# A change to a kernel

A Trainium2 kernel in raw Bass. Each change is traced through the code before it is run; then its result is given, and at the end why.

## The inputs

From the reference program:

~~~python
kernel_name = 'mk_conv_attn_hybrid_d2_conv_nchw256_r4_12e807'
~~~

The reference program's inputs, by name, type and shape:

~~~text
x: float32 [4, 64, 16, 16]
L0_conv_w1: float32 [16, 64]
L0_conv_gamma: float32 [16]
L0_conv_beta: float32 [16]
L0_conv_mean: float32 [16]
L0_conv_var: float32 [16]
L0_conv_w2: float32 [196, 16]
L0_conv_b2: float32 [196]
L0_conv_wp: float32 [64, 64]
L1_attn_Wq: float32 [64, 512]
L1_attn_Wk: float32 [64, 512]
L1_attn_Wv: float32 [64, 512]
L1_attn_Wo: float32 [512, 64]
L1_ffn_Wr: float32 [64, 8]
L1_ffn_br: float32 [8]
L1_ffn_W1: float32 [8, 64, 128]
L1_ffn_b1: float32 [8, 128]
L1_ffn_W2: float32 [8, 128, 64]
L1_ffn_b2: float32 [8, 64]
L1_ffn_gamma: float32 [64]
L1_ffn_beta: float32 [64]
~~~

## The kernel

This version passes the check below. Parts that the changes do not touch are left out, as marked.

~~~python
from contextlib import ExitStack
import concourse.bass as bass
from concourse import mybir
F32 = mybir.dt.float32
BF16 = mybir.dt.bfloat16
U32 = mybir.dt.uint32
ALU = mybir.AluOpType
ACT = mybir.ActivationFunctionType
AX = mybir.AxisListType
P = 128
B, C, H, W = 4, 64, 16, 16
HW = H * W
BH = B // 2
TOK = P
NS = HW // TOK
NT = BH * NS * 2
NQ = BH * NS
K = 7
PAD = K // 2
GC = 16
G = C // GC
CR = C // 4
QUAD = 32
GPAIR = QUAD // GC
HP = H // 2
WINR = K + 1
TAP0 = 2 * W - 1
TAPS = TAP0 + P + 1
EDGES = [*range(PAD), *range(W - PAD, W)]
# ... lines 30 to 35 left out
HEADS = 8
# ... lines 37 to 41 left out
BANK = 512
NBANK = 8
# ... lines 44 to 46 left out
C_ID, C_BLK, C_MEAN = 0, P, 2 * P
C_ROW = C_MEAN + 1
C_HALF = C_ROW + C
C_SIGN = C_HALF + B
C_OFFS = C_SIGN + B * TOPK
C_OWN = C_OFFS + B * TOPK
# ... lines 53 to 73 stand in the diff
        if name in SHARED:
            home[name] = home[SHARED[name]]
        else:
# ... lines 77 to 81 left out
HOME, EARLIER = homes()
FIRST = [(t, k, l) for t in range(BH) for k in range(TOPK) for l in range(2)]
def reads_until(j):
    return sum(1 for _, r in CHUNKS[:j + 1] if r == CHUNKS[j][1])
def build(nc, d, out):
    with ExitStack() as ctx:
        def sb(name, shape, dt=F32):
            return ctx.enter_context(nc.sbuf_tensor(name, shape, dt))
        def sem(name):
            return ctx.enter_context(nc.semaphore(name))
        consts = sb("consts", [P, C_END])
        ident = consts[:, C_ID:C_ID + P]
        blk = consts[:, C_BLK:C_BLK + P]
# ... lines 95 to 99 left out
        group = front[:, F_GROUP:F_GROUP + P]
        own = consts[:, C_OWN:C_OWN + 2 * GPAIR]
        meanw = consts[:, C_MEAN:C_MEAN + 1]
# ... lines 103 to 109 stand in the diff
        bn_t = sb("bn_t", [P, 7])
        w2r = sb("w2r", [P, G * K * K])
        w2a = sb("w2a", [P, G * K * K], BF16)
# ... lines 113 to 115 left out
        wpg = sb("wpg", [P, GPAIR, 2, C])
        wpx = sb("wpx", [P, GPAIR, 2, C])
        cen = sb("cen", [P, P])
# ... lines 119 to 125 stand in the diff
        br = sb("br", [1, EXP])
        fw1 = sb("fw1", [P, EXP, FF])
        fw2 = sb("fw2", [P, EXP, C])
# ... lines 129 to 132 left out
        xp = sb("xp", [P, BH, H + 2 * PAD, W])
# ... lines 134 to 138 left out
        taps = sb("taps", [P, G, 1 + len(EDGES), TAPS], BF16)
# ... lines 140 to 144 left out
        dsb = sb("dsb", [P, NQ, GPAIR, P])
        t = sb("t", [P, NT, C])
        tq = sb("tq", [P, NT, C])
        ss = sb("ss", [P, NT])
        ev = sb("ev", [P, NT])
        evr = sb("evr", [P, NT])
# ... lines 151 to 171 stand in the diff
        t2 = sb("t2", [P, NT, C])
        t2T = sb("t2T", [P, BH, HW])
        f = sb("f", [P, NT, C])
        fT = sb("fT", [P, BH, HW])
# ... lines 176 to 196 left out
        norms = {k: (sb(k + "_st", [P, NT, 6]), sb(k + "_mv", [P, NT, 2]), sb(k + "_sd", [P, NT]), sb(k + "_nb", [P, NQ])) for k in "efn"}
        ps = ctx.enter_context(nc.psum_tensor("ps", [P, NBANK, BANK], F32))
        def bank(name):
            return ps[:, HOME[name], :]
        written = sem("psum_written")
        read_v = sem("psum_read_by_vector")
        read_a = sem("psum_read_by_scalar")
        read_o = sem("psum_sums_read_by_scalar")
# ... lines 205 to 223 stand in the diff
        def involution_reads(eng, copy, names, read):
            for name in names:
                wait_chunk(eng, name)
                src = bank(name)
                i = int(name[1:])
                if name[0] == "x":
                    t_, q = divmod(4 * i, HP)
                    copy(xw[:, t_, q:q + 4, :], src).then_inc(read, 1)
# ... lines 232 to 235 left out
        def read_product(eng, copy, i, read):
            wait_chunk(eng, f"d{i}")
            copy(dsb[:, i, :, :].rearrange("p g (h w) -> p g h w", h=8),
                 bank(f"d{i}")[:, 0:2 * P].rearrange("p (h g w) -> p g h w", h=8, g=GPAIR)).then_inc(read, 1)
# ... lines 240 to 243 left out
        def first_layer(eng, b, copied, bias):
# ... lines 245 to 247 left out
            for k in range(TOPK):
                eng.tensor_copy(w1s[r, t_, k, :].unsqueeze(1), fw1[r, bass.ds(mine[k], 1), :]).then_inc(copied, 1)
            if l:
                eng.wait_ge(copied, TOPK * (t_ + 1))
            for k in range(TOPK):
                eng.tensor_copy(b1s[:, b, k:k + 1], fb1T[:, bass.ds(mine[k], 1)]).then_inc(bias, 1)
            return mine
        def second_layer(eng, b, mine, scaled):
            for k in range(TOPK):
                eng.tensor_scalar(w2s[:, b, k, :].unsqueeze(1), fw2[:, bass.ds(mine[k], 1), :], gate[:, b, k:k + 1], None, ALU.mult).then_inc(scaled, 1)
        def edge_taps(copy, v, done):
# ... lines 259 to 261 left out
            dst = taps[:, :, v, at:at + K * W].rearrange("p g (i j) -> p g i j", j=W)[:, :, :, lo:hi]
            copy(dst, w2c[:, :, :, lo:hi]).then_inc(done, 1)
        def high_half(ap):
            return ap.bitcast(BF16).rearrange("p (n two) -> p n two", two=2)[:, :, 1]
        @block.sync
        def _(sp):
            sp.dma_start(front[:, :], d["front"]).then_inc(dma["front"], 16)
            sp.dma_start(w2r[:, :], d["w2r"]).then_inc(dma["w2"], 16)
            sp.dma_start(x[:, :, :], d["x"].rearrange("(t u) c h w -> (u c) t (h w)", t=BH)).then_inc(dma["x"], 16)
            sp.dma_start(wpg[:, :, :, :], d["wpg"]).then_inc(dma["wp"], 16)
# ... lines 272 to 280 stand in the diff
            for l in range(2):
                sp.dma_start(gb[l * C:(l + 1) * C, 0:1], d["L1_ffn_gamma"].rearrange("(c o) -> c o", o=1)).then_inc(dma["gb"], 16)
                sp.dma_start(gb[l * C:(l + 1) * C, 1:2], d["L1_ffn_beta"].rearrange("(c o) -> c o", o=1)).then_inc(dma["gb"], 16)
            for l in range(2):
                sp.dma_start(fw1[l * C:(l + 1) * C, :, :], d["L1_ffn_W1"].rearrange("e c f -> c e f")).then_inc(dma["w_ffn"], 16)
            sp.dma_start(fw2[:, :, :], d["L1_ffn_W2"].rearrange("e f j -> f e j")).then_inc(dma["w_ffn"], 16)
            for i in range(BH):
                sp.wait_ge(made["result"], i + 1)
                sp.dma_start(out.rearrange("(t u) c h w -> (u c) t (h w)", t=BH)[:, i, :], res[:, i, :]).then_inc(stored, 16)
            sp.wait_ge(stored, 16 * BH)
        @block.gpsimd
        def _(pool):
            def zero(ap, name):
                return pool.memset(ap, 0.0).then_inc(const[name], 1)
# ... lines 295 to 302 stand in the diff
            pool.dma_start(fb2[:, :, :], d["L1_ffn_b2"].rearrange("(o e) j -> o e j", o=1).broadcast_to([P, EXP, C])).then_inc(dma["fb2"], 16)
            pool.wait_ge(made["tap_parts"], 1)
# ... lines 305 to 331 stand in the diff
            pool.wait_ge(dma["w_ffn"], 48)
            pool.wait_ge(dma["fb1"], 16)
            pool.wait_ge(made["choice"], 1)
            chosen = {}
            for i, b in enumerate((1, 3)):
                chosen[b] = first_layer(pool, b, made["w1s_g"], made["b1s_g"])
                pool.wait_ge(made["b1s_g"], TOPK * (i + 1))
            for i, b in enumerate((1, 3)):
                for k in range(TOPK):
                    pool.tensor_copy(w2c_g[:, i, k, :].unsqueeze(1), fw2[:, bass.ds(chosen[b][k], 1), :]).then_inc(made["w2c_g"], 1)
            wait_read(pool, "gates")
            pool.wait_ge(made["w2c_g"], 2 * TOPK)
            for i, b in enumerate((1, 3)):
                pool.tensor_tensor(w2s[:, b, :, :], w2c_g[:, i, :, :], gate[:, b, :].unsqueeze(2).to_broadcast([P, TOPK, C]), ALU.mult).then_inc(made["w2s_g"], 1)
            pool.wait_ge(dma["fb2"], 16)
            pool.wait_ge(made["f"], NQ)
            pool.wait_ge(made["f_g"], NQ)
            for i in range(BH):
                b = 2 * i + 1
                for k in range(TOPK):
                    pool.tensor_copy(b2t[:, k, :].unsqueeze(1), fb2[:, bass.ds(chosen[b][k], 1), :]).then_inc(made["bias_parts"], 1)
                pool.wait_ge(made["bias_parts"], (TOPK + 1) * i + TOPK)
                pool.tensor_tensor(b2t[:, :, :], b2t[:, :, :], gate[:, b, :].unsqueeze(2).to_broadcast([P, TOPK, C]), ALU.mult).then_inc(made["bias_parts"], 1)
# ... lines 355 to 358 left out
                pool.tensor_tensor(fb[:, 4 * i:4 * i + 4, :].rearrange("p (s l) c -> p s (l c)", s=NS), f[:, 4 * i:4 * i + 4, :].rearrange("p (s l) c -> p s (l c)", s=NS),
                                   b2s[:, 2 * i:2 * i + 2, :].rearrange("p l c -> p (l c)").unsqueeze(1).to_broadcast([P, NS, P]), ALU.add).then_inc(made["residual_bias"], 1)
        @block.scalar
        def _(act):
# ... lines 363 to 365 left out
            def copy(dst, src):
                return act.activation(dst, src, ACT.Copy)
            def root(k, i):
                _, mv, sd, _ = norms[k]
                act.wait_ge(made[k + "_var"], i + 1)
                act.activation(sd[:, 2 * i:2 * i + 2], mv[:, 2 * i:2 * i + 2, 1], ACT.Sqrt, bias=eps[:, :]).then_inc(made[k + "_std"], 1)
            def apply(k, dst, src, i):
                _, _, sd, nb = norms[k]
# ... lines 374 to 384 left out
            def scale_input(i, j):
                act.wait_ge(made["e_inverse"], i + 1)
                act.activation(ts[:, j, :], t[:, j, :], ACT.Copy, scale=evr[:, j:j + 1]).then_inc(made["scaled_by_scalar"], 1)
            def read_output(i):
                act.wait_ge(made["attn_out"], i + 1)
                copy(t2[:, 2 * i:2 * i + 2, :], bank(f"o{i}")[:, 0:P]).then_inc(read_o, 1)
            act.wait_ge(const["eps"], 1)
            act.wait_ge(dma["front"], 16)
            act.activation(bn_t[:, 0:1], bnv[:, 3:4], ACT.Sqrt, bias=eps[:, :]).then_inc(made["bn_std"], 1)
            act.wait_ge(made["channel_moments"], 1)
            act.activation(gd[:, 0:1], gmv[:, 1:2], ACT.Sqrt, bias=eps[:, :]).then_inc(made["group_deviations"], 1)
            act.wait_ge(dma["w2"], 16)
            copy(w2a[:, :], w2r[:, :]).then_inc(made["w2_first"], 1)
            act.wait_ge(made["w2_rest"], 1)
            copy(w2b[:, :], w2d[:, :]).then_inc(made["w2_second"], 1)
            act.wait_ge(made["bn_scale_shift"], 1)
            wait_chunk(act, "y")
            act.activation(yf[:, :, :, :], bank("y").rearrange("p (o v) -> p o v", v=P)[:, 0, :].rearrange("p (q r w) -> p w r q", r=2, w=WB), ACT.Relu,
                           bias=bn_t[:, 5:6], scale=bn_t[:, 6:7]).then_inc(read_a, 1)
            act.wait_ge(made["tap_parts"], 1)
            act.wait_ge(const["taps"], 2)
            for v in (3, 4, 6):
                edge_taps(copy, v, made["taps"])
            involution_reads(act, copy, [c for c, r in CHUNKS[INDEX["x0"]:INDEX["x3"] + 1] if r == "A"], read_a)
            act.wait_ge(dma["wp"], 16)
            act.activation(wpx[:, :, :, :], wpg[:, :, :, :], ACT.Copy, scale=-1.0 / C, accum_out=wpm[:, 0:1]).then_inc(made["projection_means"], 1)
            involution_reads(act, copy, [c for c, r in CHUNKS[INDEX["w0"]:INDEX["w7"] + 1] if r == "A"], read_a)
            read_product(act, copy, 0, read_a)
            sum_squares(0)
            read_product(act, copy, 2, read_a)
            center_input(0)
# ... lines 416 to 448 stand in the diff
            copy(m[C:, :, 1, :], bank("m")[C:, BANK - BH * C:].rearrange("p (t j) -> p t j", t=BH)).then_inc(made["m_read_by_scalar"], 1)
            for i in range(NQ):
                read_output(i)
# ... lines 452 to 454 left out
            apply("f", f, t2, 0)
            root("f", 3)
            apply("f", f, t2, 1)
            apply("f", f, t2, 2)
# ... lines 459 to 462 left out
            act.activation(t2T[:, :, :], bank("t2T"), ACT.Identity, bias=gb[:, 1:2]).then_inc(read_a, 1)
            wait_read(act, "logits")
            act.activation(rt[:, 0, :], bank("logits")[0:B, 0:EXP], ACT.Exp, bias=rs[:, 0:1], accum_out=rs[:, 1:2]).then_inc(made["exp_first"], 1)
            wait_chunk(act, "fT")
            copy(fT[:, :, :], bank("fT")).then_inc(read_a, 1)
            act.wait_ge(made["scaled_first_softmax"], 1)
            act.activation(rt[:, 2, :], rt[:, 1, :], ACT.Exp, accum_out=rs[:, 3:4]).then_inc(made["exp_second"], 1)
            act.wait_ge(made["two_best"], 1)
            act.activation(etop[:, :], top[:, 0:TOPK], ACT.Exp).then_inc(made["exp_second"], 1)
# ... lines 472 to 489 left out
        def _(dve):
# ... lines 491 to 510 left out
            def stats(k, src, i):
# ... lines 512 to 515 left out
            def moments(k, i):
                st, mv, _, _ = norms[k]
# ... lines 518 to 524 left out
            def shift(k, i):
                _, mv, sd, nb = norms[k]
# ... lines 527 to 530 left out
            def apply(k, dst, src, i, tiles=1):
                _, mv, sd, _ = norms[k]
# ... lines 533 to 567 left out
            for i in range(BH):
                wait_chunk(dve, f"gn{i}")
                dve.tensor_scalar(xp[:, i, PAD:PAD + H, :], x[:, i, :].rearrange("p (h w) -> p h w", h=H),
                                  bank(f"gn{i}")[:, 0:1], bank(f"gn{i}")[:, 1:2], ALU.subtract, ALU.mult).then_inc(read_v, 1)
# ... lines 572 to 575 left out
            dve.tensor_tensor(bn_t[:, 5:6], bnv[:, 1:2], bn_t[:, 4:5], ALU.subtract).then_inc(made["bn_scale_shift"], 1)
            dve.wait_ge(made["w2_second"], 1)
            dve.wait_ge(const["taps"], 2)
            dve.scalar_tensor_tensor(w2c[:, :, :, :].rearrange("p g i j -> p (g i j)"), w2b[:, :], mask[:, 1:2], w2d[:, :], ALU.mult, ALU.add).then_inc(made["tap_parts"], 1)
            dve.wait_ge(made["tap_parts"], 1)
            at = TAP0 - PAD
            dve.tensor_copy(taps[:, :, 0, at:at + K * W].rearrange("p g (i j) -> p g i j", j=W)[:, :, :, 0:K], w2c[:, :, :, :]).then_inc(made["taps"], 1)
            flat_y, flat_r = yf[:, :, :, :].rearrange("p w r q -> p (w r q)"), yr[:, :, :, :, :].rearrange("p k w r q -> p k (w r q)")
            wait_read(dve, "y")
            dve.tensor_tensor(flat_r[:, 0, :], flat_y, high_half(flat_y), ALU.subtract).then_inc(made["reduction_parts"], 1)
            dve.wait_ge(made["reduction_parts"], 1)
            dve.tensor_tensor(flat_r[:, 1, :], flat_r[:, 0, :], high_half(flat_r[:, 0, :]), ALU.subtract).then_inc(made["reduction_parts"], 1)
            dve.wait_ge(const["bias_rows"], 1)
            for half in range(2):
                wait_chunk(dve, f"ys{2 * half + 1}")
                two = HOME[f"ys{2 * half}"]
                dve.tensor_copy(yc[0:BIAS0, 8 * half:8 * half + 8, :, :, :].rearrange("p (j w) r l q -> p j (w r l q)", j=2),
                                ps[0:BIAS0, two:two + 2, 0:HW]).then_inc(read_v, 2)
            mine = [c for c, r in CHUNKS[INDEX["x3"]:INDEX["w7"] + 1] if r == "V"]
            involution_reads(dve, dve.tensor_copy, mine, read_v)
            dve.wait_ge(made["projection_means"], 1)
            dve.wait_ge(dma["const"], 16)
            dve.wait_ge(dma["wp"], 16)
# ... lines 599 to 608 stand in the diff
                dve.wait_ge(made["attn_in"], i + 1)
                for j in (2 * i, 2 * i + 1):
                    ins = dve.bn_stats(norms["e"][0][:, j, :], bank(f"t{i}")[:, (j - 2 * i) * C:(j - 2 * i + 1) * C])
                ins.then_inc(made["input_stats"], 1)
            def input_moments(i):
                st, mv, _, _ = norms["e"]
                dve.wait_ge(made["input_stats"], i // 2 + 1)
                dve.bn_aggr(mv[:, 2 * i, :], st[:, 2 * i, :])
                dve.bn_aggr(mv[:, 2 * i + 1, :], st[:, 2 * i + 1, :]).then_inc(made["e_var"], 1)
            def input_variance(i):
                if i % 2 == 0:
                    dve.wait_ge(made["squares_summed"], i // 2 + 1)
                    ins = dve.tensor_scalar(ev[:, 2 * i:2 * i + 2], ss[:, 2 * i:2 * i + 2], 1.0 / C, EPS, ALU.mult, ALU.add)
                else:
                    dve.wait_ge(made["e_var"], i // 2 + 1)
                    ins = dve.tensor_scalar(ev[:, 2 * i:2 * i + 2], norms["e"][1][:, 2 * i:2 * i + 2, 1], EPS, None, ALU.add)
                ins.then_inc(made["input_variances"], 1)
# ... lines 626 to 635 stand in the diff
            input_stats(1)
            input_moments(1)
# ... lines 638 to 668 stand in the diff
                src = ps[:, two:two + 2, 0:HH * VC].rearrange("p l (k c) -> p l k c", c=VC)
                dve.reciprocal(rsum[:, i, :, :], src[:, :, :, C]).then_inc(made["row_sums_inverted"], 1)
                dve.wait_ge(made["row_sums_inverted"], i + 1)
                dve.tensor_tensor(pv[:, i, :, :, :, :].rearrange("p l k t c -> p l (k t) c"), src[:, :, :, 0:C],
                                  rsum[:, i, :, :].unsqueeze(3).to_broadcast([P, 2, HH, C]), ALU.mult).then_inc(read_v, 2)
            dve.wait_ge(const["m"], 1)
            wait_chunk(dve, "m")
            dve.tensor_copy(m[0:C, :, 0, :], bank("m")[0:C, BANK - BH * C:].rearrange("p (t j) -> p t j", t=BH)).then_inc(read_v, 1)
            for step, i in (stats, 0), (stats, 1), (moments, 0), (stats, 2), (moments, 1), (stats, 3), (invert, 0), (moments, 2), (shift, 0), \
# ... lines 678 to 686 left out
            dve.tensor_tensor(fsm[:, :].rearrange("p (t l) -> p t l", l=2), bank("fsum")[:, 0:BH].unsqueeze(2).to_broadcast([P, BH, 2]),
                              half_of.rearrange("p (t l) -> p t l", l=2), ALU.mult).then_inc(read_v, 1)
            wait_chunk(dve, "logits")
            dve.tensor_reduce(rs[:, 0:1], bank("logits")[0:B, 0:EXP], AX.X, ALU.max, negate=True).then_inc(read_v, 1)
            dve.wait_ge(made["exp_first"], 1)
            dve.reciprocal(rs[:, 2:3], rs[:, 1:2]).then_inc(made["row_sum_inverted"], 1)
            wait_chunk(dve, "loads")
            dve.tensor_scalar(rsc[:, :], bank("loads")[0:B, 0:EXP], float(HW) / CAPACITY, 1.0, ALU.mult, ALU.max).then_inc(read_v, 1)
            wait_read(dve, "loads")
            link(dve.reciprocal(rsc[:, :], rsc[:, :]))
            dve.scalar_tensor_tensor(rt[:, 1, :], rt[:, 0, :], rs[:, 2:3], rsc[:, :], ALU.mult, ALU.mult).then_inc(made["scaled_first_softmax"], 1)
# ... lines 698 to 742 left out
        def _(pe):
            def begin(name):
                if EARLIER[name]:
                    wait_read(pe, EARLIER[name])
                return bank(name)
            def mm(dst, lhsT, rhs, start=True, stop=True):
                return pe.matmul(dst, lhsT, rhs, start=start, stop=stop)
            def keep_warm(name, n):
                dst = begin(name)
                for _ in range(n):
                    mm(dst, zeros[:, 0:P], zeros[:, :])
# ... lines 754 to 803 left out
            for half in range(2):
                wait_read(pe, f"ys{2 * half + 1}")
                dsts = [begin(f"w{G * half + g}") for g in range(G)]
                for g in range(G):
                    for w in range(8 * half, 8 * half + 8):
                        v = EDGES.index(w) + 1 if w in EDGES else 0
                        for r in range(2):
                            at = TAP0 - W * r - w
                            c0 = ((w - 8 * half) * 2 + r) * 2 * BH * HP
                            ins = mm(dsts[g][:, c0:c0 + 2 * BH * HP], taps[:, g, v, at:at + P], yc[:, w, r, :, :])
                    ins.then_inc(written, 1)
            pe.wait_ge(dma["cen"], 16)
            for i in range(NQ):
                t_, s = divmod(i, NS)
                mm(begin(f"t{i}")[:, 0:P], x[:, t_, s * TOK:(s + 1) * TOK], cen[:, :], True, False).then_inc(written, 1)
            wait_read(pe, "w6")
            wait_read(pe, "w7")
            def group_product(i):
                t_, s = divmod(i, NS)
                dst = begin(f"d{i}")
                for j in range(4):
                    q = 4 * s + j
                    for quad in range(P // QUAD):
                        l, g = divmod(quad * GPAIR, G)
                        r = slice(quad * QUAD, (quad + 1) * QUAD)
                        ins = mm(dst[r, j * C:(j + 1) * C], xw[:, t_, q, r], wt[:, l, t_, q, :, g:g + GPAIR, :])
                ins.then_inc(written, 1)
            def project(i):
                wait_read(pe, f"d{i}")
                for g in range(GPAIR):
                    ins = mm(bank(f"t{i}")[:, 0:P], dsb[:, i, g, :], wpc[:, g, :, :], False, g == GPAIR - 1)
                ins.then_inc(made["attn_in"], 1)
            def residual(i):
                t_, s = divmod(i, NS)
# ... lines 838 to 845 stand in the diff
            for i in range(2, NQ):
                project(i - 2)
                group_product(i)
            project(2)
# ... lines 850 to 916 stand in the diff
                dsts = [begin(f"v{i}{l}") for l in range(2)]
                for q in range(HH):
                    hd = i * HH + q
                    o = slice(hd % 2 * C, hd % 2 * C + C)
                    for t_ in range(BH):
# ... lines 922 to 942 stand in the diff
            for i in range(NQ):
                t_, s = divmod(i, NS)
                mm(bank(f"o{i}")[:, 0:P], eT[:, t_, s * TOK:(s + 1) * TOK], m[:, t_, :, :], False, True).then_inc(made["attn_out"], 1)
            dst = begin("t2T")
            for i in range(NQ):
                wait_read(pe, f"o{i}")
# ... lines 949 to 955 stand in the diff
                pe.wait_ge(made["f"], i + 1)
                pe.wait_ge(made["f_g"], i + 1)
                ins = mm(fsum_[:, t_:t_ + 1], f[:, 2 * i:2 * i + 2, :], meanw, s == 0, s == NS - 1)
                if i == NQ - 1:
                    ins.then_inc(written, 1)
                last = pe.transpose(fT_[:, i * P:(i + 1) * P], f[:, 2 * i:2 * i + 2, :], ident)
# ... lines 962 to 968 stand in the diff
            mm(dst, ones[0:1, 0:B], br[:, :], True, False)
            pe.wait_ge(dma["wr"], 32)
            wait_read(pe, "fsum")
            mm(dst, fsm[:, :], wr[:, :], False, True).then_inc(written, 1)
            dst = begin("loads")[0:B, 0:EXP]
            keep_warm("h0", WARM["logits"])
            pe.wait_ge(made["row_sum_inverted"], 1)
            wait_read(pe, "logits")
            mm(dst, rs[:, 2:3].to_broadcast([B, B]), rt[:, 0, :]).then_inc(written, 1)
# ... lines 978 to 984 left out
            wait_read(pe, "fT")
            for i, (t_, k, l) in enumerate(FIRST):
                r = slice(l * C, (l + 1) * C)
                if i == 2:
                    dst = begin("gates")[:, 0:B * TOPK]
                    pe.wait_ge(made["gate_rows"], 1)
                    mm(dst, ones[0:B, :], gdiag[:, :]).then_inc(written, 1)
                pe.wait_ge(made["w1s_g" if l else "w1s"], TOPK * t_ + k + 1)
                mm(begin(f"h{i}")[:, 0:HW], w1s[r, t_, k, :], fT[r, t_, :]).then_inc(written, 1)
            for i in range(NQ):
# ... lines 995 to 1003 left out
                ins.then_inc(written, 1)
            keep_warm("nT0", WARM["norm3"])
            for i in range(BH):
# ... lines 1007 to 1012 left out
                ins.then_inc(written, 1)
NAMES = ["x", "L1_attn_Wq", "L1_attn_Wk", "L1_ffn_Wr", "L1_ffn_br", "L1_ffn_W1",
         "L1_ffn_W2", "L1_ffn_b2", "L1_ffn_gamma", "L1_ffn_beta"]
def shape_constants(np):
    c = np.zeros((P, C_END), np.float32)
# ... lines 1018 to 1022 left out
        for l in range(2):
            c[:, C_OWN + 2 * g + l] = (p // C == l) & (p % QUAD // GC == g)
    c[:, C_HALF:C_HALF + B] = p[:, None] // C == np.arange(B)[None, :] % 2
# ... lines 1026 to 1032 stand in the diff
    for i, v in enumerate((gamma, beta, mean, var)):
        f[:, F_BN + i] = np.tile(v, 2 * YBLK)
    w2r = np.zeros((P, G * K * K), np.float32)
    for j, row in enumerate(YROWS):
        if row is not None:
            r = slice(CR * j, CR * (j + 1))
# ... lines 1039 to 1052 left out
    wpg = np.zeros((2, GPAIR, GC * 2, GPAIR, 2, C), np.float32)
    for l in range(2):
        for half in range(2):
# ... lines 1056 to 1058 left out
def kernel(**inputs):
# ... lines 1060 to 1066 left out
    wvT = np.ones((2, C, HEADS, VC), np.float32)
# ... lines 1068 to 1079 left out
~~~

## The check

Each version is built for the chip and then run in the instruction-level simulator with its race detector on. The run must end, and the outputs must be finite and agree with the reference within bounds. A version can fail by a data race, a semaphore race, a deadlock, NaN or inf, wrong values, a read of memory that it has not written, or a refusal by the build. The simulator fills memory that was never written with NaN and refuses most reads of bytes that still belong to an earlier tile. The race detector takes semaphore waits and drains, with what follows from them, as order. Queue order serves between TensorE's matmuls and transposes, except in the row-tile case below; on another engine it does not order a compute instruction's write after an earlier compute instruction's read, whatever the distance. It also counts as data races, when nothing orders them, two engines on one PSUM bank and 32-partition quadrant, reads included; two matmuls from different row tiles of one tiling mode into one bank and quadrant; and two Pool instructions in which different Q7 cores both read or both write the same 16 partitions, the cores being counted from each operand's start partition. A wait on an engine's compute instruction covers its earlier compute instructions. Most reads of SBUF or PSUM bytes last written under another tensor's name are refused, padding included.

## Change 1, to the kernel above

~~~diff
--- before.py
+++ after.py
@@ -53,21 +53,25 @@
 C_END = C_OWN + 2 * GPAIR
 HH = HEADS // 2
 VC = C + 1
-WARM = {"start": 7, "stats": 2, "bands": 1, "norm1": 1, "gram": 1, "scores": 1,
-        "deviations": 1, "softmax": 1, "m": 2, "output": 2, "norm2": 1,
+ROW0 = 2 * HEADS * BH
+WARM = {"start": 7, "stats": 2, "bands": 1, "norm1": 1, "gram": 1,
+        "values": 1, "m": 2, "output": 2, "norm2": 1,
         "logits": 2, "loads": 3, "scaled": 2, "two_best": 2, "choice": 4, "norm3": 5}
 CHUNKS = [
     ("gn0", "V"), ("gn1", "V"), ("y", "A"), ("x0", "A"), ("x1", "A"), ("x2", "A"), ("ys0", "V"), ("ys1", "V"), ("ys2", "V"), ("ys3", "V"), ("x3", "A"),
     ("w0", "V"), ("w1", "V"), ("w2", "A"), ("w3", "A"), ("w4", "V"), ("w5", "A"), ("w6", "V"), ("w7", "A"),
     ("t0", "O"), ("t1", "O"), ("t2", "O"), ("t3", "O"), ("d0", "A"), ("d1", "V"), ("d2", "A"), ("d3", "V"),
-    ("gram", "V"), ("gq0", "V"), ("gq1", "A"), ("gm", "V"), ("attn0", "V"), ("attn1", "V"), ("eT", "A"), ("avar", "A"),
-    ("o0", "O"), ("o1", "O"), ("o2", "O"), ("v00", "V"), ("v01", "V"), ("v10", "V"), ("v11", "V"), ("o3", "O"), ("m", "V"),
+    ("gram", "V"), ("gq00", "V"), ("gq01", "V"), ("gq10", "A"), ("gq11", "A"), ("a00", "V"), ("a01", "V"), ("a10", "V"), ("a11", "V"),
+    ("avar", "A"), ("rows", "A"), ("eT", "A"), ("o0", "O"), ("v00", "V"), ("v01", "V"), ("v10", "V"), ("v11", "V"),
+    ("o1", "O"), ("o2", "O"), ("o3", "O"), ("m", "V"),
     ("t2T", "A"), ("fsum", "V"), ("fT", "A"), ("logits", "V"), ("loads", "V"),
     ("h0", "A"), ("h1", "A"), ("gates", "V"), ("h2", "A"), ("h3", "A"), ("h4", "A"), ("h5", "A"),
     ("h6", "A"), ("h7", "A"), ("ffn0", "V"), ("ffn1", "V"), ("ffn2", "V"), ("ffn3", "V"), ("nT0", "V"), ("nT1", "V"),
 ]
 INDEX = {name: j for j, (name, _) in enumerate(CHUNKS)}
 SHARED = {"m": "v00"}
+UNCOUNTED = ("o0", "o1", "o2", "o3", "rows")
+WRITTEN = {name: sum(1 for other, _ in CHUNKS[:j + 1] if other not in UNCOUNTED) for j, (name, _) in enumerate(CHUNKS)}
 def homes():
     home, earlier, last, ring = {}, {}, {}, 0
     for name, _ in CHUNKS:
@@ -103,7 +107,7 @@
         half_of = consts[:, C_HALF:C_HALF + B]
         sign_of = consts[0:B, C_SIGN:C_SIGN + B * TOPK]
         offs_of = consts[0:B, C_OFFS:C_OFFS + B * TOPK]
-        blk_row = consts[0:C, C_ROW:C_ROW + C]
+        blk_row = consts[:, C_ROW:C_ROW + C]
         ones = sb("ones", [P, P])
         eps = sb("eps", [P, 1])
         zeros = sb("zeros", [P, BANK], BF16)
@@ -119,7 +123,7 @@
         wpm = sb("wpm", [P, 1])
         wpc = sb("wpc", [P, GPAIR, 2, C])
         wq = sb("wq", [P, HEADS * C])
-        wk = sb("wk", [P, HEADS, 2, C])
+        wk = sb("wk", [P, HEADS, C])
         wvT = sb("wvT", [P, HEADS, VC])
         wo = sb("wo", [P, HH, C])
         wr = sb("wr", [P, EXP])
@@ -151,21 +155,21 @@
         ts = sb("ts", [P, NT, C])
         e = sb("e", [P, NT, C])
         eT = sb("eT", [P, BH, HW])
-        gram = sb("gram", [P, BH, P])
-        gq = sb("gq", [P, BH, HEADS, C])
-        ac = sb("ac", [P, HEADS, BH, C])
-        asq = sb("asq", [P, HEADS, BH, C])
-        gm = sb("gm", [P, BH, HEADS, 2])
-        rsq = sb("rsq", [C, HEADS, BH, 2])
-        ast = sb("ast", [P, HEADS, BH])
-        asd = sb("asd", [P, HEADS, BH])
-        ar = sb("ar", [P, HEADS, BH])
+        gram = sb("gram", [P, BH, C])
+        gq = sb("gq", [P, 2, HEADS, C])
+        ac = sb("ac", [P, 2, BH, HH, C])
+        asq = sb("asq", [P, 2, BH, HH, C])
+        gm = sb("gm", [P, 2, HEADS])
+        rsq = sb("rsq", [P, BH, HH, 2, 2])
+        ast = sb("ast", [P, 2, BH, HH])
+        asd = sb("asd", [P, 2, BH, HH])
+        ar = sb("ar", [P, 2, BH, HH])
         wqs = sb("wqs", [P, HEADS])
         wqm = sb("wqm", [P, HEADS])
         wqc = sb("wqc", [P, HEADS * C])
-        wks = sb("wks", [P, HEADS, 2])
-        wkm = sb("wkm", [P, HEADS, 2])
-        prob = sb("prob", [P, HEADS, BH, C])
+        wks = sb("wks", [P, HEADS])
+        wkm = sb("wkm", [P, HEADS])
+        prob = sb("prob", [P, 2, BH, HH, C])
         rsum = sb("rsum", [P, 2, 2, HH])
         pv = sb("pv", [P, 2, 2, HH // 2, BH, C])
         m = sb("m", [P, BH, 2, C])
@@ -205,19 +209,19 @@
         v_seq = sem("vector_steps")
         dma = {k: sem("loaded_" + k) for k in ("const", "x", "xg", "front", "w2", "wp", "wq", "wk", "wv", "wo", "wr", "w_ffn", "fb1", "fb2", "gb", "br", "cen")}
         stored = sem("stored")
-        const = {k: sem("made_" + k) for k in ("wk", "wks", "taps", "gram", "m", "xp", "ones", "eps", "zeros", "bias_rows")}
+        const = {k: sem("made_" + k) for k in ("rsq", "taps", "m", "xp", "ones", "eps", "zeros", "bias_rows")}
         made = {k: sem("done_" + k) for k in (
             "taps", "e", "wqs", "wks", "wqm", "wkm", "wqc", "wkc", "prob", "f", "gate", "w1s", "w1s_g", "w2s", "w2s_g", "b1s", "b1s_g", "b2s", "b2s_g", "bias_parts", "w2c_g", "n", "bn_std", "e_g", "e_nb", "attn_in", "f_g", "n_g",
             "e_rs", "f_rs", "n_rs", "f_nb", "n_nb", "attn_out", "e_var", "e_std", "f_var", "f_std", "n_var", "n_std", "result",
             "tap_parts", "score_deviations_inverted", "row_sums_inverted", "residual_bias", "values_weighted", "group_variances", "group_deviations", "projection_means", "projection_centred", "squares_summed", "input_stats", "input_variances", "input_roots", "e_inverse",
-            "scaled_by_scalar", "scaled_by_vector", "scaled_by_pool", "row_parts", "row_parts_squared",
-            "gram_read_by_scalar", "scores_squared", "score_deviations", "m_read_by_scalar",
+            "scaled_by_scalar", "scaled_by_vector", "scaled_by_pool", "row_parts", "row_parts_squared", "gq_by_scalar",
+            "gram_read_by_scalar", "weighted_means", "scores_squared", "score_deviations", "m_read_by_scalar",
             "exp_first", "row_sum_inverted", "scaled_first_softmax", "two_best", "exp_second", "gate_difference", "gate_tanh",
             "gate_rows", "choice", "channel_moments",
             "bn_scale_shift", "reduction_parts", "w2_first", "w2_rest", "w2_second", "group_scales", "score_sums")}
         block = ctx.enter_context(nc.Block())
         def wait_chunk(eng, name):
-            eng.wait_ge(written, INDEX[name] + 1)
+            eng.wait_ge(written, WRITTEN[name])
         def wait_read(eng, name):
             j = INDEX[name]
             eng.wait_ge({"V": read_v, "A": read_a, "O": read_o}[CHUNKS[j][1]], reads_until(j))
@@ -272,9 +276,8 @@
             sp.dma_start(cen[:, :], d["cen"]).then_inc(dma["cen"], 16)
             for l in range(2):
                 sp.dma_start(wq[l * C:(l + 1) * C, :], d["L1_attn_Wq"]).then_inc(dma["wq"], 16)
-            sp.wait_ge(const["wk"], 1)
             for l in range(2):
-                sp.dma_start(wk[l * C:(l + 1) * C, :, l, :], d["L1_attn_Wk"].rearrange("c (h e) -> c h e", h=HEADS)).then_inc(dma["wk"], 16)
+                sp.dma_start(wk[l * C:(l + 1) * C, :, :], d["L1_attn_Wk"].rearrange("c (h e) -> c h e", h=HEADS)).then_inc(dma["wk"], 16)
             sp.dma_start(wvT[:, :, :], d["wvT"]).then_inc(dma["wv"], 16)
             sp.dma_start(fb1T[:, :], d["b1T"]).then_inc(dma["fb1"], 16)
             sp.dma_start(wo[:, :, :], d["wo"]).then_inc(dma["wo"], 16)
@@ -295,8 +298,6 @@
             zero(xp[:, :, 0:PAD, :], "xp")
             zero(xp[:, :, PAD + H:, :], "xp")
             zero(taps[:, 0:G // 2, :, :], "taps")
-            zero(wk[:, :, :, :], "wk")
-            zero(wks[:, :, :], "wks")
             for l in range(2):
                 pool.dma_start(wr[l * C:(l + 1) * C, :], d["L1_ffn_Wr"]).then_inc(dma["wr"], 16)
             pool.dma_start(br[:, :], d["L1_ffn_br"].rearrange("(o e) -> o e", o=1)).then_inc(dma["br"], 16)
@@ -305,27 +306,24 @@
             pool.wait_ge(const["taps"], 2)
             for v in (1, 2, 5):
                 edge_taps(pool.tensor_copy, v, made["taps"])
-            zero(gram[:, :, :], "gram")
             zero(m[:, :, :, :], "m")
-            pool.wait_ge(made["wks"], 2)
-            pool.tensor_scalar(wkm[:, :, :], wks[:, :, :], 1.0 / C, None, ALU.mult).then_inc(made["wkm"], 1)
+            zero(rsq[:, :, :, :, :], "rsq")
+            pool.wait_ge(made["wks"], 1)
+            pool.tensor_scalar(wkm[:, :], wks[:, :], 1.0 / C, None, ALU.mult).then_inc(made["wkm"], 1)
             pool.wait_ge(made["wkm"], 1)
-            for l in range(2):
-                half = slice(l * C, (l + 1) * C)
-                pool.tensor_tensor(wk[half, :, l, :], wk[half, :, l, :], wkm[half, :, l].unsqueeze(2).to_broadcast([C, HEADS, C]), ALU.subtract).then_inc(made["wkc"], 1)
-            pool.wait_ge(made["wkc"], 2)
-            for i in range(NQ - 1):
-                j = 2 * i + 1
-                wait_read(pool, f"t{i}")
-                pool.wait_ge(made["e_inverse"], i + 1)
-                pool.tensor_scalar(ts[:, j, :], t[:, j, :], evr[:, j:j + 1], None, ALU.mult).then_inc(made["scaled_by_pool"], 1)
+            pool.tensor_tensor(wk[:, :, :], wk[:, :, :], wkm[:, :].unsqueeze(2).to_broadcast([P, HEADS, C]), ALU.subtract).then_inc(made["wkc"], 1)
             pool.wait_ge(made["wqs"], 1)
             pool.tensor_scalar(wqm[:, :], wqs[:, :], 1.0 / C, None, ALU.mult).then_inc(made["wqm"], 1)
             pool.wait_ge(made["wqm"], 1)
             pool.tensor_tensor(wqc[:, :].rearrange("p (h d) -> p h d", h=HEADS), wq[:, :].rearrange("p (h d) -> p h d", h=HEADS),
                                wqm[:, :].unsqueeze(2).to_broadcast([P, HEADS, C]), ALU.subtract).then_inc(made["wqc"], 1)
-            pool.wait_ge(made["scaled_by_pool"], NQ - 1)
-            pool.wait_ge(made["scaled_by_scalar"], 3)
+            for i in (0, 2):
+                j = 2 * i + 1
+                wait_read(pool, f"t{i}")
+                pool.wait_ge(made["e_inverse"], i + 1)
+                pool.tensor_scalar(ts[:, j, :], t[:, j, :], evr[:, j:j + 1], None, ALU.mult).then_inc(made["scaled_by_pool"], 1)
+            pool.wait_ge(made["scaled_by_pool"], 2)
+            pool.wait_ge(made["scaled_by_scalar"], 2)
             pool.wait_ge(made["scaled_by_vector"], 2)
             pool.wait_ge(made["input_roots"], 1)
             pool.tensor_tensor(e[:, :, :], ts[:, :, :], norms["e"][2][:, :].unsqueeze(2).to_broadcast([P, NT, C]), ALU.mult).then_inc(made["e"], 1)
@@ -416,33 +414,36 @@
             wait_read(act, "t0")
             scale_input(0, 0)
             center_input(1)
-            wait_read(act, "t1")
-            scale_input(1, 2)
             sum_squares(2)
             center_input(2)
             center_input(3)
-            wait_read(act, "t3")
-            scale_input(3, 7)
+            scale_input(2, 4)
             act.wait_ge(made["input_variances"], NQ)
             act.activation(norms["e"][2][:, :], ev[:, :], ACT.Sqrt).then_inc(made["input_roots"], 1)
-            act.wait_ge(const["gram"], 1)
             wait_chunk(act, "gram")
-            copy(gram[C:, :, C:], bank("gram")[C:, 0:BH * P].rearrange("p (t q) -> p t q", t=BH)[:, :, C:]).then_inc(made["gram_read_by_scalar"], 1)
-            wait_chunk(act, "gq1")
-            copy(gq[:, :, HH:, :], bank("gq1").rearrange("p (t h e) -> p t h e", t=BH, h=HH)).then_inc(read_a, 1)
+            copy(gram[C:, :, :], bank("gram")[C:, 0:BH * P].rearrange("p (t q) -> p t q", t=BH)[:, :, C:]).then_inc(made["gram_read_by_scalar"], 1)
+            wait_chunk(act, "gq11")
+            two = HOME["gq10"]
+            copy(gq[:, :, HH:, :], ps[:, two:two + 2, 0:HH * C]).then_inc(made["gq_by_scalar"], 1)
+            copy(gm[:, :, :], ps[:, two:two + 2, HH * C:HH * C + HEADS]).then_inc(read_a, 2)
             for i in range(2):
-                wait_chunk(act, f"attn{i}")
-                act.activation(asq[:, HH * i:HH * (i + 1), :, :], bank(f"attn{i}"), ACT.Square).then_inc(made["scores_squared"], 1)
+                wait_chunk(act, f"a{i}1")
+                two = HOME[f"a{i}0"]
+                act.activation(asq[:, i, :, :, :], ps[:, two:two + 2, 0:HH * C].rearrange("p t (h d) -> p t h d", h=HH), ACT.Square).then_inc(made["scores_squared"], 1)
+            act.wait_ge(const["rsq"], 1)
             act.wait_ge(made["row_parts"], 1)
-            act.activation(rsq[:, :, :, :], bank("avar")[0:C, 2 * HEADS * BH:4 * HEADS * BH], ACT.Square).then_inc(made["row_parts_squared"], 1)
+            two = HOME["avar"]
+            for r in range(2):
+                half = slice(r * C, (r + 1) * C)
+                act.activation(rsq[half, :, :, r, :], ps[half, two:two + 2, ROW0:ROW0 + 2 * HH].rearrange("p t (h l) -> p t h l", l=2), ACT.Square).then_inc(made["row_parts_squared"], 1)
+            wait_chunk(act, "avar")
+            act.activation(asd[:, :, :, :], bank("avar")[:, 0:HEADS * BH], ACT.Sqrt, bias=eps[:, :]).then_inc(read_a, 2)
+            act.preload_act_table(ACT.Exp)
+            for i in range(2):
+                wait_read(act, f"a{i}1")
+                act.activation(prob[:, i, :, :, :], ac[:, i, :, :, :], ACT.Exp).then_inc(made["prob"], 1)
             wait_chunk(act, "eT")
             copy(eT[:, :, :], bank("eT")).then_inc(read_a, 1)
-            wait_chunk(act, "avar")
-            act.activation(asd[:, :, :], bank("avar")[:, 0:HEADS * BH], ACT.Sqrt, bias=eps[:, :]).then_inc(read_a, 1)
-            act.preload_act_table(ACT.Exp)
-            for i in range(2):
-                wait_read(act, f"attn{i}")
-                act.activation(prob[:, HH * i:HH * (i + 1), :, :], ac[:, HH * i:HH * (i + 1), :, :], ACT.Exp).then_inc(made["prob"], 1)
             act.preload_act_table(ACT.Sqrt)
             act.wait_ge(const["m"], 1)
             wait_chunk(act, "m")
@@ -599,10 +600,7 @@
             dve.scalar_tensor_tensor(wpc[:, :, :, :].rearrange("p g l c -> p (g l) c"), own.unsqueeze(2).to_broadcast([P, 2 * GPAIR, C]), wpm[:, 0:1],
                                      wpg[:, :, :, :].rearrange("p g l c -> p (g l) c"), ALU.mult, ALU.add).then_inc(made["projection_centred"], 1)
             dve.wait_ge(dma["wk"], 32)
-            dve.wait_ge(const["wks"], 1)
-            for l in range(2):
-                r = slice(l * C, (l + 1) * C)
-                dve.reduce_sum(wks[r, :, l], wk[r, :, l, :], AX.X).then_inc(made["wks"], 1)
+            dve.reduce_sum(wks[:, :], wk[:, :, :], AX.X).then_inc(made["wks"], 1)
             dve.wait_ge(dma["wq"], 32)
             dve.reduce_sum(wqs[:, :], wq[:, :].rearrange("p (h e) -> p h e", h=HEADS), AX.X).then_inc(made["wqs"], 1)
             def input_stats(i):
@@ -626,10 +624,11 @@
             def input_inverse(i):
                 dve.wait_ge(made["input_variances"], i + 1)
                 dve.reciprocal(evr[:, 2 * i:2 * i + 2], ev[:, 2 * i:2 * i + 2]).then_inc(made["e_inverse"], 1)
-            def input_scale(i, j):
+            def input_scale(i):
+                j = 2 * i
                 wait_read(dve, f"t{i}")
                 dve.wait_ge(made["e_inverse"], i + 1)
-                dve.tensor_scalar(ts[:, j, :], t[:, j, :], evr[:, j:j + 1], None, ALU.mult).then_inc(made["scaled_by_vector"], 1)
+                dve.tensor_tensor(ts[:, j:j + 2, :], t[:, j:j + 2, :], evr[:, j:j + 2].unsqueeze(2).to_broadcast([P, 2, C]), ALU.mult).then_inc(made["scaled_by_vector"], 1)
             read_product(dve, dve.tensor_copy, 1, read_v)
             input_variance(0)
             input_inverse(0)
@@ -638,31 +637,30 @@
             read_product(dve, dve.tensor_copy, 3, read_v)
             input_variance(1)
             input_inverse(1)
+            input_scale(1)
+            input_stats(3)
             input_variance(2)
             input_inverse(2)
-            input_stats(3)
             input_moments(3)
-            input_scale(2, 4)
             input_variance(3)
             input_inverse(3)
-            input_scale(3, 6)
-            dve.wait_ge(const["gram"], 1)
+            input_scale(3)
             wait_chunk(dve, "gram")
             gr_ps = bank("gram")[:, 0:BH * P].rearrange("p (t q) -> p t q", t=BH)
-            dve.tensor_copy(gram[0:C, :, 0:C], gr_ps[0:C, :, 0:C]).then_inc(read_v, 1)
-            wait_chunk(dve, "gq0")
-            dve.tensor_copy(gq[:, :, 0:HH, :], bank("gq0").rearrange("p (t h e) -> p t h e", t=BH, h=HH)).then_inc(read_v, 1)
-            wait_chunk(dve, "gm")
-            dve.tensor_copy(gm[:, :, :, :], bank("gm")[:, 0:BH * HEADS * 2].rearrange("p (t h l) -> p t h l", t=BH, l=2)).then_inc(read_v, 1)
+            dve.tensor_copy(gram[0:C, :, :], gr_ps[0:C, :, 0:C]).then_inc(read_v, 1)
+            wait_chunk(dve, "gq01")
+            two = HOME["gq00"]
+            dve.tensor_copy(gq[:, :, 0:HH, :], ps[:, two:two + 2, 0:HH * C].rearrange("p l (h d) -> p l h d", h=HH)).then_inc(read_v, 2)
             for i in range(2):
                 dve.wait_ge(made["scores_squared"], i + 1)
-                dve.reduce_sum(ast[:, HH * i:HH * (i + 1), :], asq[:, HH * i:HH * (i + 1), :, :], AX.X).then_inc(made["score_sums"], 1)
+                dve.reduce_sum(ast[:, i, :, :], asq[:, i, :, :, :], AX.X).then_inc(made["score_sums"], 1)
             wait_read(dve, "avar")
-            dve.reciprocal(ar[:, :, :], asd[:, :, :]).then_inc(made["score_deviations_inverted"], 1)
+            dve.reciprocal(ar[:, :, :, :], asd[:, :, :, :]).then_inc(made["score_deviations_inverted"], 1)
             dve.wait_ge(made["score_deviations_inverted"], 1)
             for i in range(2):
-                dve.tensor_tensor(ac[:, HH * i:HH * (i + 1), :, :], bank(f"attn{i}").rearrange("p (h t e) -> p h t e", h=HH, t=BH),
-                                  ar[:, HH * i:HH * (i + 1), :].unsqueeze(3).to_broadcast([P, HH, BH, C]), ALU.mult).then_inc(read_v, 1)
+                two = HOME[f"a{i}0"]
+                dve.tensor_tensor(ac[:, i, :, :, :], ps[:, two:two + 2, 0:HH * C].rearrange("p t (h d) -> p t h d", h=HH),
+                                  ar[:, i, :, :].unsqueeze(3).to_broadcast([P, BH, HH, C]), ALU.mult).then_inc(read_v, 2)
             for i in range(2):
                 wait_chunk(dve, f"v{i}1")
                 two = HOME[f"v{i}0"]
@@ -838,8 +836,7 @@
                 dst = begin(f"o{i}")[:, 0:P]
                 mm(dst, x[:, t_, s * TOK:(s + 1) * TOK], ident, True, False)
                 for g in range(GPAIR):
-                    ins = mm(dst, dsb[:, i, g, :], wpg[:, g, :, :], False, False)
-                ins.then_inc(written, 1)
+                    mm(dst, dsb[:, i, g, :], wpg[:, g, :, :], False, False)
             group_product(0)
             group_product(1)
             pe.wait_ge(made["projection_centred"], 1)
@@ -850,67 +847,73 @@
             def gram_part(i, dst):
                 t_, s = divmod(i, NS)
                 wait_read(pe, f"t{i}")
-                pe.wait_ge(made["scaled_by_scalar"], (1, 2, 2, 3)[i])
-                pe.wait_ge(made["scaled_by_pool"], (1, 2, 3, 3)[i])
-                pe.wait_ge(made["scaled_by_vector"], (0, 0, 1, 2)[i]) if i >= 2 else None
+                if i % 2:
+                    pe.wait_ge(made["scaled_by_vector"], i // 2 + 1)
+                else:
+                    pe.wait_ge(made["scaled_by_scalar"], i // 2 + 1)
+                    pe.wait_ge(made["scaled_by_pool"], i // 2 + 1)
                 return mm(dst[:, t_ * P:(t_ + 1) * P], t[:, 2 * i:2 * i + 2, :], ts[:, 2 * i:2 * i + 2, :], s == 0, s == NS - 1)
             project(3)
             pe.wait_ge(made["scaled_by_scalar"], 1)
             dst = begin("gram")
             gram_part(0, dst)
-            keep_warm("attn0", WARM["norm1"])
+            keep_warm("a00", WARM["norm1"])
             gram_part(1, dst)
-            keep_warm("attn0", WARM["norm1"])
+            keep_warm("a00", WARM["norm1"])
             gram_part(2, dst)
             gram_part(3, dst).then_inc(written, 1)
-            keep_warm("attn0", WARM["gram"])
+            keep_warm("a00", WARM["gram"])
             pe.wait_ge(dma["wq"], 32)
             wait_read(pe, "gram")
             pe.wait_ge(made["gram_read_by_scalar"], 1)
             for i in range(2):
-                dst = begin(f"gq{i}")
+                for l in range(2):
+                    r = slice(l * C, (l + 1) * C)
+                    ins = mm(begin(f"gq{i}{l}")[:, 0:HH * C], gram[r, :, :], wq[r, i * HH * C:(i + 1) * HH * C])
+                    if i == 0:
+                        ins.then_inc(written, 1)
+            pe.wait_ge(made["wkm"], 1)
+            for l in range(2):
+                r = slice(l * C, (l + 1) * C)
+                mm(bank(f"gq1{l}")[:, HH * C:HH * C + HEADS], gram[r, :, :], wkm[r, :]).then_inc(written, 1)
+            pe.wait_ge(made["wkc"], 1)
+            for i in range(2):
+                if i == 0:
+                    wait_read(pe, "gq01")
+                else:
+                    pe.wait_ge(made["gq_by_scalar"], 1)
+                dsts = [begin(f"a{i}{t_}") for t_ in range(BH)]
+                for q in range(HH):
+                    for l in range(2):
+                        for t_ in range(BH):
+                            r = slice(t_ * C, (t_ + 1) * C)
+                            ins = mm(dsts[t_][l * C:(l + 1) * C, q * C:(q + 1) * C], wk[r, i * HH + q, :], gq[r, l, i * HH + q, :])
+                            if q == HH - 1 and l == 1:
+                                ins.then_inc(written, 1)
+            dst = begin("avar")
+            dsts = [dst, begin("rows")]
+            pe.wait_ge(made["wqc"], 1)
+            wait_read(pe, "gq11")
+            for hd in range(HEADS):
                 for t_ in range(BH):
-                    ins = mm(dst[:, t_ * HH * C:(t_ + 1) * HH * C], gram[:, t_, :], wq[:, i * HH * C:(i + 1) * HH * C])
-                ins.then_inc(written, 1)
-            dst = begin("gm")
-            pe.wait_ge(made["wks"], 2)
-            pe.wait_ge(made["wkm"], 1)
-            for t_ in range(BH):
-                ins = mm(dst[:, t_ * HEADS * 2:(t_ + 1) * HEADS * 2], gram[:, t_, :], wkm[:, :, :])
-            ins.then_inc(written, 1)
-            pe.wait_ge(made["wkc"], 2)
-            for i in range(2):
-                wait_read(pe, f"gq{i}")
-                dst = begin(f"attn{i}")
-                for q in range(HH):
-                    hd = i * HH + q
-                    ins = mm(dst[:, q * P:(q + 1) * P], wk[:, hd, :, :], gq[:, :, hd, :])
-                ins.then_inc(written, 1)
-            dst = begin("avar")
-            pe.wait_ge(made["wqc"], 1)
-            wait_read(pe, "gm")
-            for hd in range(HEADS):
-                c0 = 2 * HEADS * BH + hd * 4
-                ins = mm(dst[0:C, c0:c0 + 4], wqc[:, hd * C:(hd + 1) * C], gm[:, :, hd, :])
+                    r = slice(t_ * C, (t_ + 1) * C)
+                    o = slice(hd % 2 * C, hd % 2 * C + C)
+                    c0 = ROW0 + hd // 2 * 2
+                    ins = mm(dsts[t_][o, c0:c0 + 2], wqc[r, hd * C:(hd + 1) * C], gm[r, :, hd])
             ins.then_inc(made["row_parts"], 1)
-            pe.wait_ge(made["scores_squared"], 1)
-            keep_warm("eT", WARM["scores"])
             pe.wait_ge(made["e"], 1)
             eT_ = begin("eT")
             for i in range(NQ):
                 ins = pe.transpose(eT_[:, i * P:(i + 1) * P], e[:, 2 * i:2 * i + 2, :], ident)
-            ins.then_inc(written, 1)
-            pe.wait_ge(made["row_parts_squared"], 1)
+            pe.wait_ge(made["row_parts_squared"], 2)
             for l in range(2):
-                mm(dst[l * C:(l + 1) * C, 0:HEADS * BH], blk_row, rsq[:, :, :, l], True, False)
+                mm(dst[l * C:(l + 1) * C, 0:HEADS * BH].rearrange("p (i t q) -> p i t q", i=2, t=BH), blk_row,
+                   rsq[:, :, :, :, l].rearrange("p t (i k) r -> p i t (k r)", i=2), True, False)
             pe.wait_ge(made["score_sums"], 2)
-            mm(dst[:, 0:HEADS * BH], blk, ast[:, :, :], False, True).then_inc(written, 1)
-            residual(0)
-            residual(1)
-            wait_read(pe, "avar")
-            keep_warm("o2", WARM["deviations"])
-            wait_read(pe, "attn0")
-            keep_warm("o2", WARM["softmax"])
+            mm(dst[:, 0:HEADS * BH], blk, ast[:, :, :, :], False, True).then_inc(written, 1)
+            ins = pe.transpose(eT_[:, 0:P], e[:, 0:2, :], ident).then_inc(written, 1)
+            for i in range(3):
+                residual(i)
             pe.wait_ge(dma["wv"], 16)
             for i in range(2):
                 pe.wait_ge(made["prob"], i + 1)
@@ -922,21 +925,23 @@
                         c0 = (q // 2 * BH + t_) * VC
                         for l in range(2):
                             r = slice(l * C, (l + 1) * C)
-                            ins = mm(dsts[l][o, c0:c0 + VC], prob[r, hd, t_, :], wvT[r, hd, :])
+                            ins = mm(dsts[l][o, c0:c0 + VC], prob[r, i, t_, q, :], wvT[r, hd, :])
                             if q == HH - 1 and t_ == BH - 1:
                                 ins.then_inc(written, 1)
             pe.wait_ge(dma["wo"], 16)
             for i in range(HH):
                 if i % 2 == 0:
-                    residual(2 + i // 2)
                     if i == 0:
+                        residual(3)
                         dst = begin("m")[:, BANK - BH * C:]
+                    else:
+                        keep_warm("fT", WARM["values"])
                     wait_read(pe, f"v{i // 2}1")
                 for l in range(2):
                     for t_ in range(BH):
                         ins = mm(dst[l * C:(l + 1) * C, t_ * C:(t_ + 1) * C], pv[:, i // 2, l, i % 2, t_, :], wo[:, i, :], i == 0 and t_ == 0, i == HH - 1 and t_ == BH - 1)
             ins.then_inc(written, 1)
-            keep_warm("h0", WARM["m"])
+            keep_warm("fT", WARM["m"])
             wait_read(pe, "eT")
             wait_read(pe, "m")
             pe.wait_ge(made["m_read_by_scalar"], 1)
@@ -949,7 +954,7 @@
                 ins = pe.transpose(dst[:, i * P:(i + 1) * P], t2[:, 2 * i:2 * i + 2, :], ident)
                 if i == NQ - 1:
                     ins.then_inc(written, 1)
-                keep_warm("h0", WARM["output"])
+                keep_warm("fT", WARM["output"])
             fT_, fsum_ = begin("fT"), begin("fsum")
             for i in range(NQ):
                 t_, s = divmod(i, NS)
@@ -962,7 +967,7 @@
                 if i == NQ - 1:
                     last.then_inc(written, 1)
                 else:
-                    keep_warm("h0", WARM["norm2"])
+                    keep_warm("logits", WARM["norm2"])
             dst = begin("logits")[0:B, 0:EXP]
             pe.wait_ge(const["ones"], 1)
             pe.wait_ge(dma["br"], 16)
@@ -1026,7 +1031,7 @@
     for b in range(B):
         c[b, C_SIGN + TOPK * b:C_SIGN + TOPK * (b + 1)] = [0.5, -0.5]
         c[b, C_OFFS + TOPK * b:C_OFFS + TOPK * (b + 1)] = 0.5
-    c[0:C, C_ROW:C_ROW + C] = 1.0 / C
+    c[:, C_ROW:C_ROW + C] = 1.0 / C
     return c
 def front_layout(np, w1, gamma, beta, mean, var, w2, b2, wp):
     f = np.zeros((P, F_END), np.float32)
~~~

### Trace

1. Hunks in order.
   - Constants: `ROW0` is 32, `WARM` is trimmed, the chunk list is rebuilt, and `o*` and `rows` leave the `written` count.
   - `blk_row` takes 128 partitions. `wk`, `gram`, `gq`, `gm`, `rsq`, `ast`, `ac` and `prob` are reshaped.
   - Semaphores: const `wk`, `wks` and `gram` go. `rsq`, `gq_by_scalar` and `weighted_means` come.
   - Sync: the `wk` load loses its wait.
   - Pool: zeroing of `wk`, `wks` and `gram` goes, `rsq` is zeroed, and input scaling covers tiles 1 and 5.
   - Scalar: scaling covers tiles 0 and 4. Gram, gq, score, row-part and exp reads are rewritten, and `eT` moves later.
   - Vector: one `wks` sum, scaling by pairs, new gq and score reads.
   - TensorE: row-tiled gq, gm, scores and row parts; `residual` moved; new warm targets.
   - Host: `C_ROW` is filled on all partitions.

2. Banks. The ring code is partly left out. Eight banks taken in list order give t0..t3 = 3..6, d0..d3 = 7,0,1,2, gram 3, gq00/01 = 4,5, gq10/11 = 6,7, a00..a11 = 0..3, avar 4, rows 5, eT 6, o0 7, v00..v11 = 0..3, o1..o3 = 4,5,6, m 0, t2T 7, fsum 0, fT 1, logits 2. Every pair read as `two:two + 2` is adjacent. Later reads of ffn banks are in left-out lines and are not judged.

3. `written` counts. TensorE increments in this order: gram 1, gq00, gq01, gq10 and gq11 (the last two on the `wkm` products), a00, a01, a10, a11, avar, eT, v00..v11, m. `WRITTEN` skips only `rows` and `o*`, and `residual` no longer increments. The repeated `pe.transpose(eT_[:, 0:P], ...)` gives eT its increment after avar, which is list order. It rewrites the same values before any read.

4. Read counts. Vector adds 1 for gram, 2 for gq0x, 2 for each score pair and 2 for each v pair. Scalar adds 2 for gq1x, 2 for avar and rows, then 1 for eT. These match the list, so `reads_until` selects the intended reads.

5. Do different row tiles meet in one bank? gq uses row half `l` into bank `gq{i}{l}`, and its gm columns 256..263 use the same half. Scores use half `t_` into `a{i}{t_}`. Row parts use half `t_` into avar or rows. Values use half `l` into `v{i}{l}`. One row tile per bank closes this.

6. Is bank reuse safe against the second reader? Gram is also read by Scalar, and TensorE waits `made["gram_read_by_scalar"]` before gq, hence before a11. Vector's statistics of t1 and t3 precede its gram read, on which gq waits. Scalar's squares of a-banks precede avar's read, on which Vector's score read waits, so v00 is ordered after both.

7. avar accumulation. Row parts occupy columns 32..39, and PE waits `row_parts_squared` 2 before the column 0..15 group. The two `blk_row` products start on partitions 0-63 and 64-127, different quadrants; the `blk` product then accumulates on bits set in all four. A start clears bits and not data, as the Trainium skill's PSUM page says, and the row parts are already consumed.

8. Indices. For hd = 5: parity 1, pair 2, column 36. `rsq[64:, t, 2, 1, l]` receives it; with i = 1, k = 0, r = 1 the output column is i = 1, q = 1, so hd = 5 again. `ast[:, i, t, q]` has the same order. The half of `rsq` left unwritten by Scalar is zeroed by Pool, and `act.wait_ge(const["rsq"], 1)` orders that zeroing.

9. wk path. Vector waits 32 on the load and writes `wks`; Pool waits `wks` 1, then `wkm` 1, then centres `wk`; PE waits `wkm` and `wkc`. No unwritten bytes remain, since `wk` and `gram` are now filled in both halves.

10. Tile cover. Scalar scales 0 and 4, Pool 1 and 5, Vector 2,3 and 6,7. `gram_part` waits scalar and pool at 1 then 2, and vector at 1 then 2. Pool's `e` waits 2, 2, 2. All eight tiles are covered.

11. Who orders the read of `t` in each scaling? Vector and Pool both call `wait_read` on `t{i}`. On Scalar, tile 0 keeps `wait_read(act, "t0")`. The removed lines took `wait_read(act, "t1")` and `wait_read(act, "t3")` with them. The new call is:
   - `center_input(2)`
   - `center_input(3)`
   - `scale_input(2, 4)`

   No `wait_read(act, "t2")` stands before it. `scale_input` reads `t[:, 4, :]` and waits only for `made["e_inverse"]` at 3. `center_input`'s body is left out, but chunk `t2` is counted by `read_o`, and every other scaler of `t` waits on that count, so it is what fills `t[:, 4:6, :]`.

12. Does `e_inverse` 3 imply that centring of t2 completed? It comes from `input_inverse(2)`, which waits `input_variances` 3. `input_variance(2)` waits `squares_summed` 2, set by `sum_squares(2)`, issued before `center_input(2)`. Earlier on Vector, `input_scale(1)` waits for `t1`, which is `read_o` 2 and covers the centrings only through `center_input(1)`. `input_stats(3)` waits `attn_in` 4; the PE chain there is `project(3)`, which waits for d3 and not for t2. Pool's wait for t2 is not followed by anything Scalar waits for. The chain misses the centring.

13. Does Scalar's queue order serve? The check gives queue order as order only for TensorE. The Trainium skill's VectorE page reports stale same-engine reads without a semaphore, including a ScalarE accumulator output used as the next op's scale; one intervening DVE op removed that effect on silicon. Here one centring lies between, but it gives the detector no covering wait or drain. The write of `t[:, 4, :]` and its read by `scale_input(2, 4)` stay unordered.

14. Remaining places. `keep_warm("fT")` waits for v01's read, already awaited before the first m product. `keep_warm("logits")` waits for v10. o1, o2 and o3 wait for avar, rows and eT reads, none of which waits on them, so no cycle appears.

15. Weighing: bank, count, shape and deadlock questions close on printed lines. The one open access is Scalar's read of centred tile 4, which lost the kind of wait its predecessors had. It is missing on every schedule, so the detector should report a data race on `t` first. What remains uncertain is a wait inside the unseen `center_input`.

Verdict before the run: it fails with a data race (chance of passing: 14 in 100).

### Result

The version failed with a data race.

~~~text
RaceCondition: Single-core race (core 0)
READ(t) without proper synchronization with prior op WRITE(t) which is Activation instruction #29, but this READ is only synchronized with Activation instructions through #28.
Prior Instruction I-303 : ACT Activation wait:S[done_squares_summed]>=2 out=[dt.float32@t_set+256:[[512, 128], [1, 128]]] in=[dt.float32@ps_set+2560:[[4096, 128], [1, 128]], 0, 1, 0] func=ActivationFunctionType.Copy  update:S[psum_sums_read_by_scalar]++1
Current Instruction I-307 : ACT Activation wait:S[done_e_inverse]>=3 out=[dt.float32@ts_set+256:[[512, 128], [1, 64]]] in=[dt.float32@t_set+256:[[512, 128], [1, 64]], 0, dt.float32@evr_set+4:[[8, 128], [1, 1]], 0] func=ActivationFunctionType.Copy  update:S[done_scaled_by_scalar]++1
~~~

## Trying a fix

Steps 11 to 13 found this fault: the message's write I-303 is the centring into `t` of chunk t2, Activation #29, and its read I-307 is `scale_input(2, 4)`, whose `e_inverse` 3 reaches only #28. A `wait_read` on t2 before that call supplies the missing order.

~~~diff
--- before.py
+++ after.py
@@ -418,4 +418,5 @@
             center_input(2)
             center_input(3)
+            wait_read(act, "t2")
             scale_input(2, 4)
             act.wait_ge(made["input_variances"], NQ)
~~~

The restored wait asks `read_o` for 3, which the centring of t2 itself supplies earlier in Scalar's queue, so it cannot deadlock and it covers the write at its full width. Tile 0 keeps its own wait, and Vector and Pool wait for theirs. The remaining risk is a second fault hidden behind the first: the reordered `eT`, the rewritten `avar` group, or bank reuse in lines that are left out. Chance of passing: 77 in 100.

The patched version passed the check.

The run confirms the repair: the added wait for `read_o` 3 sits on the increment that I-303 itself raises, so it cures the missing order. The patched version was not run on a chip. It adds one wait on an earlier instruction of the same queue and gives up only Scalar's freedom to start `scale_input(2, 4)` before that centring is complete; tile 4 stays on Scalar. The hidden second fault that the forecast allowed for did not show.

## Why change 1 failed

The deciding rule is the checker's: on ScalarE, queue order alone is no order, so a read of `t` needs a wait that covers its write.

Before the change, Vector scaled tile 4 through `input_scale(2, 4)`, whose `wait_read(dve, f"t{i}")` protected it. The move to Scalar brought no such wait.

Chip harm is unclear. The Trainium skill's VectorE page reports a stale ScalarE accumulator output used as the next op's scale, but its finding that one intervening op removes staleness was for DVE ops. Here `center_input(3)` intervenes. Not run on a chip.

The trace in hindsight. The forecast before the run was right, and steps 11 to 13 decided it. The run proves the conclusion of step 12, but its clause on Pool is too wide: Pool's scaling of tile 5, after its wait for t2, leads through `gram_part(2, dst)` to Scalar's `wait_chunk(act, "gram")`. That wait stands after `scale_input(2, 4)`, so the conclusion holds.

Recounted and holding: bank 5 for `t2`, `ROW0` 32, row-part columns 32..39, hd 5 at column 36, and `squares_summed` 2 for `input_variance(2)`.

The result settles step 15's doubt: whatever the unseen `center_input` holds, it supplied no covering wait. Step 2 rested on left-out ring code; the message confirms only bank 5. Step 12 rested on the unseen `sum_squares` body. The message says nothing of step 3's extra eT transpose, but the patched version keeps it and passed the check.

To carry over. When a consumer moves to the engine that produced its data, and that engine is not TensorE, check that a wait or a drain still covers the producing write. The count may be raised by the write itself, by a later compute instruction of that engine, or by work ordered after the write; a semaphore derived only from an earlier instruction of that engine covers nothing issued after it.
